# Tensor-engine warm-up matmuls at the start, and one matmul per group for the token-major transpose together with the gate logits

A Trainium2 kernel in raw Bass, reviewed for correctness before it was run.

## The reference

~~~python
import numpy as np
import jax
import jax.numpy as jnp
def _softmax(x, axis=-1):
    return jax.nn.softmax(x, axis=axis)
def _gelu(x):
    return jax.nn.gelu(x, approximate=True)
def _silu(x):
    return jax.nn.silu(x)
def _sigmoid(x):
    return jax.nn.sigmoid(x)
def _layernorm(x, axis=-1, eps=1e-05):
    m = jnp.mean(x, axis=axis, keepdims=True)
    v = jnp.var(x, axis=axis, keepdims=True)
    return (x - m) / jnp.sqrt(v + eps)
def _scatter_add(tgt, idx, src, axis=0):
    return tgt.at[idx].add(src)
def _segment_sum(src, seg, n):
    return jax.ops.segment_sum(src, seg, n)
kernel_name = 'mk_metaformer_d1_conv_nchw512_r4_29a44b'
def setup_inputs(seed: int=0):
    np.random.seed(seed)
    _w = jnp.asarray
    def _rec_inputs():
        import jax
        import jax.numpy as jnp
        _gk = jax.random.key(seed)
        x = -0.0003482 + 1 * jax.random.normal(jax.random.fold_in(_gk, 1), (4, 128, 24, 24), jnp.float32)
        return x
    x = _rec_inputs()
    def _L0_conv_setup():
        import jax, jax.numpy as jnp
        import numpy as np
        HEADS = 8
        DIM = 128
        SCALE = (DIM // HEADS) ** (-0.5)
        key = jax.random.key(seed)
        k1, k2, k3, k4 = jax.random.split(key, 4)
        B, C, H, W = (4, DIM, 24, 24)
        x = jax.random.normal(k1, (B, C, H, W), dtype=jnp.float32)
        w_qkv = jax.random.normal(k2, (3 * DIM, DIM), dtype=jnp.float32) * DIM ** (-0.5)
        w_out = jax.random.normal(k3, (DIM, DIM), dtype=jnp.float32) * DIM ** (-0.5)
        b_out = jax.random.normal(k4, (DIM,), dtype=jnp.float32) * 0.01
        return {'x': x, 'w_qkv': w_qkv, 'w_out': w_out, 'b_out': b_out}
    _L0_conv_all = _L0_conv_setup()
    _L0_conv_in = {k: v for k, v in _L0_conv_all.items() if k in ('w_qkv', 'w_out', 'b_out')}
    del _L0_conv_all
    def _L0_ffn_setup():
        import jax, jax.numpy as jnp
        import numpy as np
        K = 2
        key = jax.random.key(seed)
        k1, k2, k3, k4 = jax.random.split(key, 4)
        B, L, D, H, E = (8, 256, 128, 256, 16)
        x = jax.random.normal(k1, (B, L, D), dtype=jnp.float32)
        W_gate = jax.random.normal(k2, (D, E), dtype=jnp.float32) * 0.02
        W1 = jax.random.normal(k3, (E, D, H), dtype=jnp.float32) * 0.02
        W2 = jax.random.normal(k4, (E, H, D), dtype=jnp.float32) * 0.02
        return {'x': x, 'W_gate': W_gate, 'W1': W1, 'W2': W2}
    _L0_ffn_all = _L0_ffn_setup()
    _L0_ffn_in = {k: v for k, v in _L0_ffn_all.items() if k in ('W_gate', 'W1', 'W2')}
    del _L0_ffn_all
    return {'x': x, 'L0_conv_w_qkv': _L0_conv_in['w_qkv'], 'L0_conv_w_out': _L0_conv_in['w_out'], 'L0_conv_b_out': _L0_conv_in['b_out'], 'L0_ffn_W_gate': _L0_ffn_in['W_gate'], 'L0_ffn_W1': _L0_ffn_in['W1'], 'L0_ffn_W2': _L0_ffn_in['W2']}
def reference(x, L0_conv_w_qkv, L0_conv_w_out, L0_conv_b_out, L0_ffn_W_gate, L0_ffn_W1, L0_ffn_W2):
    import jax
    import jax.numpy as jnp
    def _L0_conv_ref(x, w_qkv, w_out, b_out):
        import jax, jax.numpy as jnp
        import numpy as np
        HEADS = 8
        DIM = 128
        SCALE = (DIM // HEADS) ** (-0.5)
        b, c, h, w = x.shape
        heads = HEADS
        d = c // heads
        qkv = jnp.einsum('bchw,oc->bohw', x, w_qkv)
        qkv = qkv.reshape(b, 3, heads, d, h, w)
        qkv = jnp.transpose(qkv, (1, 0, 2, 4, 5, 3))
        q, k, v = (qkv[0], qkv[1], qkv[2])
        dots = jnp.einsum('bhxid,bhxjd->bhxij', q, k) * SCALE
        attn = jax.nn.softmax(dots, axis=-1)
        out = jnp.einsum('bhxij,bhxjd->bhxid', attn, v)
        out = jnp.transpose(out, (0, 1, 4, 2, 3)).reshape(b, heads * d, h, w)
        out = jnp.einsum('bchw,oc->bohw', out, w_out) + b_out[None, :, None, None]
        return out
    def _L0_ffn_ref(x, W_gate, W1, W2):
        import jax, jax.numpy as jnp
        import numpy as np
        K = 2
        B, L, D = x.shape
        E = W_gate.shape[1]
        xf = x.reshape(-1, D)
        T = xf.shape[0]
        probs = jax.nn.softmax(xf @ W_gate, axis=-1)
        top_g, top_i = jax.lax.top_k(probs, K)
        gates = jnp.zeros((T, E), dtype=x.dtype).at[jnp.arange(T)[:, None], top_i].set(top_g)
        def step(y, params):
            W1e, W2e, ge = params
            h = jax.nn.gelu(xf @ W1e, approximate=False)
            return (y + ge[:, None] * (h @ W2e), None)
        y0 = jnp.zeros((T, D), dtype=x.dtype)
        y, _ = jax.lax.scan(step, y0, (W1, W2, gates.T))
        return y.reshape(B, L, D)
    def _gn(v, G=32, eps=1e-05):
        B_, C_, H_, W_ = v.shape
        g = v.reshape(B_, G, C_ // G, H_, W_)
        m = jnp.mean(g, axis=(2, 3, 4), keepdims=True)
        s = jnp.var(g, axis=(2, 3, 4), keepdims=True)
        return ((g - m) / jnp.sqrt(s + eps)).reshape(v.shape)
    def _ln_c(v, eps=1e-06):
        m = jnp.mean(v, axis=1, keepdims=True)
        s = jnp.var(v, axis=1, keepdims=True)
        return (v - m) / jnp.sqrt(s + eps)
    def _ln_t(v, eps=1e-05):
        m = jnp.mean(v, axis=-1, keepdims=True)
        s = jnp.var(v, axis=-1, keepdims=True)
        return (v - m) / jnp.sqrt(s + eps)
    def _to_tokens(v):
        B_, C_, H_, W_ = v.shape
        return v.reshape(B_, C_, H_ * W_).transpose(0, 2, 1)
    def _from_tokens(t, like):
        B_, C_, H_, W_ = like.shape
        return t.transpose(0, 2, 1).reshape(B_, C_, H_, W_)
    x = x + _L0_conv_ref(_ln_c(x), L0_conv_w_qkv, L0_conv_w_out, L0_conv_b_out)
    t = _to_tokens(x)
    t = t + _L0_ffn_ref(_ln_t(t), L0_ffn_W_gate, L0_ffn_W1, L0_ffn_W2)
    x = _from_tokens(t, x)
    return x
_drawn_inputs = setup_inputs
def setup_inputs(seed=0):
    import zlib
    import numpy as np
    out = dict(_drawn_inputs(seed))
    spreads = {}
    factors = {'L0_conv_b_out': 5.786, 'L0_ffn_W_gate': 8.0, 'L0_ffn_W1': 8.0, 'L0_ffn_W2': 8.0}
    for name, (base, spread) in spreads.items():
        noise = np.random.default_rng([zlib.crc32(name.encode()), seed]).standard_normal(out[name].shape)
        drawn = base * np.exp(spread * noise) if base else spread * noise
        out[name] = jnp.asarray(drawn.astype(out[name].dtype))
    for name, factor in factors.items():
        out[name] = (out[name] * factor).astype(out[name].dtype)
    return out
~~~

## The kernel before

This version passed the check below.

Parts that the change does not touch are left out, as marked.

~~~python
from contextlib import ExitStack
import numpy as np
import concourse.bass as bass
from concourse import mybir
F32 = mybir.dt.float32
BF16 = mybir.dt.bfloat16
I32 = mybir.dt.int32
U32 = mybir.dt.uint32
ALU = mybir.AluOpType
ACT = mybir.ActivationFunctionType
AX = mybir.AxisListType
P = 128
B, C, H, W = 4, 128, 24, 24
HEADS = 8
HD = C // HEADS
SCALE = HD ** -0.5
E = 16
HID = 256
NHALF = HID // P
EPS_C = 1e-6
EPS_T = 1e-5
TOK = B * H * W
RG = 4
WP = 32
GT = RG * W
NG = 3
CT = NG * GT
CR = NG * RG
NCH = TOK // CT
HF = 2
HQ = HEADS // HF
NP = HEADS // 2
TOPK = 2
TS = 128
CAP = TOK + TS
RW = C + 4
ID, GATE = C, C + 1
NT = (TOPK * TOK + E * (TS - 1)) // TS + 1
XB = 8
WB = 4
HEAD = NT % XB
LOOPS = NT // XB - 1
YROWS = TOPK * TOK
IN_RANGE = "clamped where the tile table is worked out"
SKIP = 8192
def build(nc, x, w_qkv, w_out, b_out, w_gate, w1, w2, out):
    x_v = x.rearrange("b c h w -> c b (h w)")
    out_v = out.rearrange("b c h w -> c b (h w)")
    slots = nc.dram_tensor("slots", (E * CAP, RW), F32, kind="Internal").ap()
    y_rows = nc.dram_tensor("y_rows", (YROWS, C), F32, kind="Internal").ap()
    ctx = ExitStack()
    with ctx:
        def sb(name, shape, dt=F32):
            return ctx.enter_context(nc.sbuf_tensor(name, shape, dt))
        def sem(name):
            return ctx.enter_context(nc.semaphore(name))
        x_sb = sb("x_sb", [P, TOK])
        t_sb = sb("t_sb", [P, TOK])
        wqkv_sb = sb("wqkv_sb", [P, 3, C])
        wout_sb = sb("wout_sb", [P, C])
        wT = sb("wT", [P, 4, C])
        bo = sb("bo", [P, 1])
        wg = sb("wg", [P, E])
        wgc = sb("wgc", [P, E])
        w_sb = sb("w_sb", [P, E, HID + NHALF * C])
        ident = sb("ident", [P, P])
        cmat = sb("cmat", [P, P])
        avg = sb("avg", [P, P])
        tri = sb("tri", [GT, GT], BF16)
        ones = sb("ones", [GT, P], BF16)
        hmask = sb("hmask", [P, HEADS])
        kmask = sb("kmask", [P, HQ])
        hscale = sb("hscale", [P, HF, HQ])
        pmask = sb("pmask", [P, 2])
        iota_e = sb("iota_e", [P, E])
        ebase = sb("ebase", [P, E])
        ids = sb("ids", [GT, TOPK, NG])
        chunk_step = sb("chunk_step", [GT, TOPK, NG])
        zero_c = sb("zero_c", [P, 1])
        eps_c = sb("eps_c", [P, 1])
        eps_t = sb("eps_t", [P, 1])
        lnv = sb("lnv", [P, CT])
        lnv2 = sb("lnv2", [GT, NG])
        pad_rows = sb("pad_rows", [P, RW])
        padid = sb("padid", [P, 1])
        sq = [sb(f"sq{i}", [P, CT]) for i in range(2)]
        rstd = sb("rstd", [P, CT])
        xn = [sb(f"xn{i}", [P, CR * WP]) for i in range(2)]
        qs = [sb(f"qs{i}", [P, CR * WP]) for i in range(2)]
        km = [sb(f"km{i}", [P, HQ, CT]) for i in range(2)]
        vs = [sb(f"vs{i}", [P, NG * C]) for i in range(2)]
        mx = sb("mx", [P, HF * NG * HQ])
        den = sb("den", [P, HF * NG * HQ])
        rden = sb("rden", [P, HF * NG * HQ])
        es = [sb(f"es{i}", [P, HF * NG * HQ, W]) for i in range(2)]
        ex = [sb(f"ex{i}", [P, HF * NG * HQ, WP]) for i in range(2)]
        exT = [sb(f"exT{i}", [P, HF * NG * HQ, WP]) for i in range(2)]
        av0 = sb("av0", [P, CT])
        o_sb = [sb(f"o_sb{i}", [P, CT]) for i in range(2)]
        tc = [sb(f"tc{i}", [P, CT]) for i in range(2)]
        bst = sb("bst", [GT, NG, 6])
        bmv = sb("bmv", [GT, NG, 2])
        rstd2 = sb("rstd2", [GT, NG])
        rows = [sb(f"rows{i}", [GT, TOPK, NG, RW]) for i in range(2)]
        lg = sb("lg", [GT, NG, E])
        m8 = sb("m8", [GT, NG, 8])
        i8 = sb("i8", [GT, NG, 8], U32)
        idx = sb("idx", [GT, TOPK, NG])
        nm0 = sb("nm0", [GT, NG])
        dm = sb("dm", [GT, NG])
        junk = sb("junk", [GT, NG, E])
        tl_sb = sb("tl_sb", [GT, NG * C + NG * E])
        esum = sb("esum", [GT, NG])
        e2 = sb("e2", [GT, NG])
        oh = sb("oh", [GT, TOPK, NG * E])
        mt = sb("mt", [GT, NG, E], BF16)
        msum = sb("msum", [GT, E])
        macc = sb("macc", [GT, E])
        maccb = sb("maccb", [GT, E], BF16)
        posb = sb("posb", [GT, NG * E])
        prod = sb("prod", [GT, TOPK, NG * E])
        destf = sb("destf", [GT, TOPK * NG])
        dest = [sb(f"dest{i}", [GT, TOPK * NG], U32) for i in range(2)]
        rg = sb("rg", [GT, NG])
        iota_t = sb("iota_t", [P, NT])
        iota_p = sb("iota_p", [P, 1])
        cnt = sb("cnt", [P, E])
        nt_i = sb("nt_i", [P, E], I32)
        nt_f = sb("nt_f", [P, E])
        ct_f = sb("ct_f", [P, E])
        one_e = sb("one_e", [P, E])
        past = sb("past", [P, NT, E + 1])
        tw = sb("tw", [P, NT, E])
        first = sb("first", [P, NT])
        c_t = sb("c_t", [P, NT])
        e_t = sb("e_t", [P, NT])
        j128 = sb("j128", [P, NT])
        start = sb("start", [P, NT])
        skip = sb("skip", [P, NT])
        e_c = sb("e_c", [P, NT])
        rowoff = sb("rowoff", [P, NT], I32)
        woff = sb("woff", [P, NT], I32)
        we = [sb(f"we{i}", [P, HID + NHALF * C]) for i in range(WB)]
        xs = [sb(f"xs{i}", [P, RW]) for i in range(XB)]
        xT = [sb(f"xT{i}", [P, TS]) for i in range(2)]
        hT = [sb(f"hT{i}", [P, NHALF, TS]) for i in range(2)]
        y_sb = [sb(f"y_sb{i}", [P, C]) for i in range(XB)]
        ret = [sb(f"ret{i}", [P, 1], U32) for i in range(XB)]
        gate = [sb(f"gate{i}", [P, 1]) for i in range(XB)]
        NY = TOK // P
        FB = 4
        YB = [(m, min(m + FB, NY)) for m in range(0, NY, FB)]
        yk = sb("yk", [P, TOPK, NY * C])
        ysum = sb("ysum", [P, NY * C])
        fin = x_sb
        ps = ctx.enter_context(nc.psum_tensor("ps", [P, 8 * 512], F32))
        def bank(i, n=512, p=P):
            return ps[0:p, i * 512:i * 512 + n]
        XC_Q, VAR_K, S0, AV0, V_B, PJ_B, TR_B, POS_B = 0, 1, 2, 4, 4, 5, 6, 7
        TL = ps[0:GT, TR_B * 512:TR_B * 512 + NG * (C + E)]
        LG = TL[:, NG * C:]
        POS = ps[0:GT, POS_B * 512:POS_B * 512 + NG * E]
        CNT = ps[0:P, POS_B * 512 + 64:POS_B * 512 + 64 + E]
        s_view = ps[:, S0 * 512:(S0 + 2) * 512].rearrange("p (f n) -> p f n", f=HF)[:, :, 0:NG * HQ * W] \
            .rearrange("p f (a j) -> p f a j", j=W)
        av_view = ps[:, AV0 * 512:(AV0 + 4) * 512].rearrange("p (r n) -> p r n", r=RG)[:, :, 0:2 * NG * W] \
            .rearrange("p r (a n) -> p r a n", a=2)
        s_cst = sem("s_cst")
        s_cstv = sem("s_cstv")
        s_free = sem("s_free")
        s_carrier = sem("s_carrier")
        s_masks = sem("s_masks")
        s_xin = [sem(f"s_xin{i}") for i in range(2)]
        s_win = sem("s_win")
        s_wl = sem("s_wl")
        s_pre = sem("s_pre")
        s_wtp = sem("s_wtp")
        s_wt = sem("s_wt")
        s_v = sem("s_v")
        s_xc = sem("s_xc")
        s_sq = sem("s_sq")
        s_var = sem("s_var")
        s_xn = sem("s_xn")
        s_qp = sem("s_qp")
        s_kp = sem("s_kp")
        s_q = sem("s_q")
        s_km = sem("s_km")
        s_vp = sem("s_vp")
        s_vs = sem("s_vs")
        s_s = sem("s_s")
        s_sub = sem("s_sub")
        s_e = sem("s_e")
        s_et = sem("s_et")
        s_av = sem("s_av")
        s_av0 = sem("s_av0")
        s_o = sem("s_o")
        s_pj = sem("s_pj")
# ... lines 198 to 228 left out
        s_rs, s_mx, s_den, s_rden, s_nrm, s_bst, s_bmv, s_rs2, s_lgs, s_m8, s_i8, s_idx, s_oh, s_ms, s_ma, \
            s_pr, s_df, s_rg, s_ids, s_lnv, s_lnv2 = [sem(f"s_{k}") for k in (
                "rs", "mx", "den", "rden", "nrm", "bst", "bmv", "rs2", "lgs", "m8", "i8", "idx", "oh", "ms",
                "ma", "pr", "df", "rg", "ids", "lnv", "lnv2")]
        NCST = 12
        CREDIT = 1
        TPI = 2
# ... lines 236 to 256 left out
        def _(sp):
# ... lines 258 to 262 left out
            sp.dma_start(x_sb[:, TOK // B:].rearrange("c (b n) -> c b n", b=B - 1),
                         x_v[:, 1:, :]).then_inc(s_xin[1], 16)
            sp.wait_ge(s_cstv, 2)
            sp.dma_start(slots.rearrange("(e p) w -> p e w", e=E)[0:TS, :, :],
                         pad_rows[:, :].unsqueeze(1).broadcast_to([P, E, RW])).then_inc(s_pre, 16)
# ... lines 268 to 308 left out
        def _(pool):
# ... lines 310 to 312 left out
            g.memset(chunk_step[:, :, :], float(CT))
            g.memset(ident[:, :], 0.0).then_inc(s_cst, 1)
            g.memset(tri[:, :], 0.0).then_inc(s_cst, 1)
            g.memset(hmask[:, :], 1.0).then_inc(s_cst, 1)
            pool.wait_ge(s_cst, 3)
            g.affine_select(out=ident[:, :], in_=ident[:, :], compare_op=ALU.not_equal, fill=1.0,
                            base=0, pattern=[[-1, P]], channel_multiplier=1).then_inc(s_cst, 1)
            g.affine_select(out=tri[:, :], in_=tri[:, :], compare_op=ALU.is_ge, fill=1.0,
# ... lines 321 to 324 left out
            g.affine_select(out=hmask[:, :], in_=hmask[:, :], compare_op=ALU.is_ge, fill=0.0,
                            base=HD - 1, pattern=[[HD, HEADS]], channel_multiplier=-1).then_inc(s_cst, 1)
            exact = dict(allow_small_or_imprecise_dtypes=True)
            g.iota(iota_e[:, :], pattern=[[1, E]], base=0, channel_multiplier=0, **exact).then_inc(s_cst, 1)
            g.iota(ebase[:, :], pattern=[[CAP, E]], base=0, channel_multiplier=0, **exact).then_inc(s_cst, 1)
# ... lines 330 to 334 left out
            def step(n, c):
# ... lines 336 to 340 left out
                if has(m):
                    pool.wait_ge(s_rows, m + 1)
                    pool.sem_inc(s_carrier, 1)
                    g.tensor_copy(rows[o][:, 1, :, 0:C], rows[o][:, 0, :, 0:C]).then_inc(s_rows2, 1)
                    pool.wait_ge(s_rows2, m + 1)
                    pool.wait_ge(s_meta, m + 1)
                    g.tensor_tensor(ids[:, :, :], ids[:, :, :], chunk_step[:, :, :], ALU.add).then_inc(s_ids, 1)
                    for k in range(TOPK):
                        for gr in range(NG):
                            g.indirect_dma_start(
                                out=slots[:, :],
                                out_offset=bass.IndirectOffsetOnAxis(
                                    ap=dest[o][:, k * NG + gr:k * NG + gr + 1], axis=0),
                                in_=rows[o][:, k, gr, :], in_offset=None).then_inc(s_scat[o], 16)
            steps(pool, step)
            step(NCH, NCH % 2)
# ... lines 357 to 366 left out
        def _(act):
# ... lines 368 to 374 left out
            act.wait_ge(s_wtp, 1)
            a.activation(wT[:, :, :], bank(1).rearrange("p (a c) -> p a c", a=4), ACT.Copy).then_inc(s_wt, 1)
            act.wait_ge(s_wtp, 2)
            a.activation(wgc[:, :], bank(0, E), ACT.Copy).then_inc(s_wt, 1)
            def squares(k, c):
                act.wait_ge(s_xc, k + 1)
                a.activation(sq[c][:, :], bank(XC_Q, CT), ACT.Square).then_inc(s_sq, 1)
            def channel_rstd(k):
                act.wait_ge(s_var, k + 1)
                if not isinstance(k, int) or k > 0:
                    act.wait_ge(s_xn, k)
                a.activation(lnv[:, :], bank(VAR_K, CT), ACT.Ln, bias=eps_c[:, 0:1]).then_inc(s_lnv, 1)
                act.wait_ge(s_lnv, k + 1)
                a.activation(rstd[:, :], lnv[:, :], ACT.Exp, scale=-0.5).then_inc(s_rs, 1)
            def queries(k, c):
                act.wait_ge(s_qp, k + 1)
                a.activation(qs[c][:, :].rearrange("p (a w) -> p a w", w=WP)[:, :, 0:W],
                             bank(XC_Q, CT).rearrange("p (a w) -> p a w", w=W), ACT.Copy).then_inc(s_q, 1)
            def masked_keys(k, c):
                act.wait_ge(s_kp, k + 1)
                for hq in range(HQ):
                    last = a.activation(km[c][:, hq, :], bank(VAR_K, CT), ACT.Identity,
                                        bias=zero_c[:, 0:1], scale=kmask[:, hq:hq + 1])
                last.then_inc(s_km, 1)
            def values(k, c):
                act.wait_ge(s_vp, k + 1)
                a.activation(vs[c][:, :], bank(V_B, NG * C), ACT.Copy).then_inc(s_vs, 1)
            def exps(k, c):
                act.wait_ge(s_sub, k + 1)
# ... lines 404 to 408 left out
            def token_rows(n):
                act.wait_ge(s_lg, n + 1)
                a.activation(tl_sb[:, :], TL, ACT.Copy).then_inc(s_tl, 1)
            def token_rstd(m):
                act.wait_ge(s_bmv, m + 1)
# ... lines 414 to 416 left out
            def gate_exps(m):
                act.wait_ge(s_m0, m + 1)
                for gr in range(NG):
                    a.activation(junk[:, gr, :], lg[:, gr, :], ACT.Exp, bias=nm0[:, gr:gr + 1],
                                 accum_out=esum[:, gr:gr + 1])
                a.activation(e2[:, :], dm[:, :], ACT.Exp).then_inc(s_gx, 1)
            def step(n, c):
# ... lines 424 to 441 left out
                if has(n):
                    token_rows(n)
            act.wait_ge(s_cstv, 2)
            squares(0, 0)
            channel_rstd(0)
            queries(0, 0)
            masked_keys(0, 0)
            squares(1, 1)
            values(0, 0)
            channel_rstd(1)
            exps(0, 0)
            queries(1, 1)
            masked_keys(1, 1)
            values(1, 1)
            squares(2, 0)
            channel_rstd(2)
            steps(act, step)
            step(NCH, NCH % 2)
            def take_xT(i, j):
                act.wait_ge(s_trx, i * XB + j + 1)
                a.activation(xT[j % 2][:, :], bank(j % 2, TS), ACT.Copy).then_inc(s_xT, 1)
            def gelu(i, j):
                act.wait_ge(s_h, i * XB + j + 1)
                a.activation(hT[j % 2][:, :, :].rearrange("p f s -> p (f s)"), bank(2 + j % 2, HID),
                             ACT.Gelu).then_inc(s_g, 1)
            def tile(i, j):
                last = isinstance(i, int)
                if not last or j + 2 < NT:
                    take_xT(i, j + 2)
                if not last or j + 1 < NT:
                    gelu(i, j + 1)
            take_xT(0, 0)
            take_xT(0, 1)
            gelu(0, 0)
            tiles(act, tile)
        @block.vector
        def _(dve):
            v = nc.vector
            for free in (s_pb, s_macc):
                dve.sem_inc(free, CREDIT)
            v.memset(zero_c[:, :], 0.0)
            v.memset(eps_c[:, :], EPS_C)
            v.memset(eps_t[:, :], EPS_T)
            v.memset(pad_rows[:, :], 0.0).then_inc(s_cstv, 1)
            dve.wait_ge(s_cstv, 1)
            v.memset(pad_rows[:, ID:ID + 1].bitcast(I32), SKIP)
            v.memset(avg[:, :], 1.0 / C)
            v.memset(ones[:, :], 1.0)
            v.memset(one_e[:, :], 1.0)
            v.memset(macc[:, :], 0.0)
            v.memset(maccb[:, :], 0.0)
            v.memset(past[:, :, 0:1], 1.0)
            for c in range(2):
                v.memset(xn[c][:, :], 0.0)
                v.memset(qs[c][:, :], 0.0)
                v.memset(ex[c][:, :, :], 0.0)
                v.memset(rows[c][:, :, :, C:], 0.0)
            dve.wait_ge(s_cst, NCST)
            for f in range(HF):
                v.tensor_scalar(hscale[:, f, :], hmask[:, f * HQ:(f + 1) * HQ], SCALE, None,
                                ALU.mult).then_inc(s_masks, 1)
            v.tensor_reduce(pmask[:, :], hmask[:, :].rearrange("c (p a) -> c a p", a=2), AX.X,
                            ALU.add).then_inc(s_masks, 1)
            dve.wait_ge(s_masks, 3)
            v.tensor_tensor(kmask[:, :], hscale[:, 0, :], hscale[:, 1, :], ALU.add)
            v.tensor_scalar(cmat[:, :], ident[:, :], -1.0 / C, None, ALU.add).then_inc(s_cstv, 1)
            def layer_norm(k, c):
                dve.wait_ge(s_rs, k + 1)
                v.tensor_tensor(xn[c][:, :].rearrange("p (a w) -> p a w", w=WP)[:, :, 0:W],
                                bank(XC_Q, CT).rearrange("p (a w) -> p a w", w=W),
                                rstd[:, :].rearrange("p (a w) -> p a w", w=W), ALU.mult).then_inc(s_xn, 1)
            NS = HF * NG * HQ
            def row_max(k, c):
                dve.wait_ge(s_s, k + 1)
                v.tensor_reduce(mx[:, :].rearrange("p (f a) -> p f a", f=HF), s_view, AX.X,
                                ALU.max).then_inc(s_mx, 1)
                dve.wait_ge(s_mx, k + 1)
                v.tensor_tensor(es[c][:, :, :].rearrange("p (f a) j -> p f a j", f=HF), s_view,
                                mx[:, :].rearrange("p (f a) -> p f a", f=HF).unsqueeze(3)
                                .broadcast_to([P, HF, NG * HQ, W]), ALU.subtract).then_inc(s_sub, 1)
            def row_sum(k, c):
                dve.wait_ge(s_e, k + 1)
                v.tensor_reduce(den[:, :], ex[c][:, :, 0:W], AX.X, ALU.add).then_inc(s_den, 1)
                dve.wait_ge(s_den, k + 1)
                v.reciprocal(rden[:, :], den[:, :]).then_inc(s_rden, 1)
            def normalise(k, c):
                dve.wait_ge(s_rden, k + 1)
                v.tensor_tensor(ex[c][:, :, 0:W], ex[c][:, :, 0:W],
                                rden[:, :].unsqueeze(2).broadcast_to([P, NS, W]), ALU.mult).then_inc(s_nrm, 1)
            def turn(k, c):
                dve.wait_ge(s_nrm, k + 1)
                v.transpose(exT[c][:, :, :].rearrange("p a w -> p (a w)"),
                            ex[c][:, :, :].rearrange("p a w -> p (a w)")).then_inc(s_et, 1)
            def attn_out(n, c):
                dve.wait_ge(s_av0, n + 1)
                v.scalar_tensor_tensor(o_sb[c][:, :].rearrange("p (r n) -> p r n", r=RG), av_view[:, :, 1, :],
                                       pmask[:, 1:2], av0[:, :].rearrange("p (r n) -> p r n", r=RG),
                                       ALU.mult, ALU.add).then_inc(s_o, 1)
            def residual(n, c):
                dve.wait_ge(s_pj, n + 1)
                if not isinstance(n, int) or n >= 2:
                    dve.wait_ge(s_tcp, n - 1 + CREDIT)
                v.scalar_tensor_tensor(tc[c][:, :], bank(PJ_B, CT), bo[:, 0:1], x_sb[:, bass.ds(n * CT, CT)],
                                       ALU.add, ALU.add).then_inc(s_t, 1)
            def token_stats(m):
                dve.wait_ge(s_tl, m + 1)
                for gr in range(NG):
                    last = v.bn_stats(bst[:, gr, :], tl_sb[:, gr * C:(gr + 1) * C])
                last.then_inc(s_bst, 1)
                dve.wait_ge(s_win, 64)
                dve.wait_ge(s_bst, m + 1)
                for gr in range(NG):
                    last = v.bn_aggr(bmv[:, gr, :], bst[:, gr, :])
                last.then_inc(s_bmv, 1)
            def normed_rows(m, c):
                dve.wait_ge(s_bmv, m + 1)
                dve.wait_ge(s_rs2, m + 1)
                dve.wait_ge(s_free, m + 1)
                for gr in range(NG):
                    last = v.tensor_scalar(rows[c][:, 0, gr, 0:C], tl_sb[:, gr * C:(gr + 1) * C],
                                           bmv[:, gr, 0:1], rstd2[:, gr:gr + 1], ALU.subtract, ALU.mult)
                last.then_inc(s_rows, 1)
            def top2(m):
                v.tensor_tensor(lg[:, :, :], tl_sb[:, NG * C:].rearrange("p (g e) -> p g e", g=NG),
                                rstd2[:, :].unsqueeze(2).broadcast_to([GT, NG, E]), ALU.mult).then_inc(s_lgs, 1)
                dve.wait_ge(s_win, 64)
                dve.wait_ge(s_lgs, m + 1)
                for gr in range(NG):
                    last = v.max(m8[:, gr, :], lg[:, gr, :])
                last.then_inc(s_m8, 1)
                dve.wait_ge(s_win, 64)
                dve.wait_ge(s_m8, m + 1)
                for gr in range(NG):
                    last = v.max_index(i8[:, gr, :], m8[:, gr, :], lg[:, gr, :])
                last.then_inc(s_i8, 1)
                v.tensor_tensor(dm[:, :], m8[:, :, 1], m8[:, :, 0], ALU.subtract)
                v.tensor_scalar(nm0[:, :], m8[:, :, 0], -1.0, None, ALU.mult).then_inc(s_m0, 1)
                dve.wait_ge(s_i8, m + 1)
                v.tensor_copy(idx[:, :, :], i8[:, :, 0:TOPK].rearrange("p g k -> p k g")).then_inc(s_idx, 1)
                dve.wait_ge(s_idx, m + 1)
                v.tensor_tensor(oh[:, :, :].rearrange("p k (g e) -> p (k g) e", e=E),
                                iota_e[0:GT, :].unsqueeze(1).broadcast_to([GT, TOPK * NG, E]),
                                idx[:, :, :].rearrange("p k g -> p (k g)").unsqueeze(2)
                                .broadcast_to([GT, TOPK * NG, E]), ALU.is_equal).then_inc(s_oh, 1)
                dve.wait_ge(s_oh, m + 1)
                v.tensor_tensor(mt[:, :, :].rearrange("p g e -> p (g e)"), oh[:, 0, :], oh[:, 1, :],
                                ALU.add).then_inc(s_mt, 1)
            def slot_rows(m, c):
                dve.wait_ge(s_mt, m + 1)
                v.tensor_reduce(msum[:, :], mt[:, :, :].rearrange("p g e -> p e g"), AX.X,
                                ALU.add).then_inc(s_ms, 1)
                dve.wait_ge(s_pos, m + 1)
                v.tensor_tensor(posb[:, :].rearrange("p (g e) -> p g e", g=NG),
                                POS.rearrange("p (g e) -> p g e", g=NG),
                                ebase[0:GT, :].unsqueeze(1).broadcast_to([GT, NG, E]), ALU.add).then_inc(s_pb, 1)
                dve.wait_ge(s_ms, m + 1)
                v.tensor_tensor(macc[:, :], macc[:, :], msum[:, :], ALU.add).then_inc(s_ma, 1)
                dve.wait_ge(s_pb, m + 1 + CREDIT)
                v.tensor_tensor(prod[:, :, :], oh[:, :, :], posb[:, :].unsqueeze(1)
                                .broadcast_to([GT, TOPK, NG * E]), ALU.mult).then_inc(s_pr, 1)
# ... lines 602 to 611 left out
                dve.wait_ge(s_ids, m + CREDIT)
                v.tensor_copy(rows[c][:, :, :, ID].bitcast(U32), ids[:, :, :])
                dve.wait_ge(s_rg, m + 1)
                v.tensor_copy(rows[c][:, 0, :, GATE], rg[:, :])
                v.tensor_tensor(rows[c][:, 1, :, GATE], rg[:, :], e2[:, :], ALU.mult).then_inc(s_meta, 1)
            def step(n, c):
                o = 1 - c
# ... lines 619 to 697 left out
                    woff[0:1, bass.ds(t, n)], engines=(dve.engine,), min_val=0,
                    max_val=(E - 1) * (HID + NHALF * C), skip_runtime_bounds_check_because=IN_RANGE)[1]
            def tile(i, j, off):
                b = j % XB
                if off is not None:
                    ahead(off, i, j + 2)
                dve.wait_ge(s_yp, i * XB + j + 1)
                v.tensor_scalar(y_sb[b][:, :], bank(6 + j % 2, C), gate[b][:, :], None,
                                ALU.mult).then_inc(s_y, 1)
            dve.wait_ge(s_wl, 16 * (1 + NHALF))
            w_flat = w_sb[:, :, :].rearrange("p e n -> p (e n)")
            offs = expert_offsets(0, HEAD + 2)
            ahead(offs[0], 0, 0)
            ahead(offs[1], 0, 1)
            for j in range(HEAD):
                tile(0, j, offs[j + 2])
            with dve.Fori(0, LOOPS) as i:
                for j0 in range(HEAD, HEAD + XB, 4):
                    for j, off in enumerate(expert_offsets(i * XB + j0 + 2, 4)):
                        tile(i, j0 + j, off)
            t0 = HEAD + LOOPS * XB
            for j0 in range(t0, NT, 4):
                offs = expert_offsets(j0 + 2, min(4, NT - j0 - 2))
                for j in range(4):
                    tile(0, j0 + j, offs[j] if j < len(offs) else None)
            for b, (n0, n1) in enumerate(YB):
                dve.wait_ge(s_yk[b], 16 * TOPK)
                v.tensor_tensor(ysum[:, n0 * C:n1 * C], yk[:, 0, n0 * C:n1 * C], yk[:, 1, n0 * C:n1 * C],
                                ALU.add).then_inc(s_ys, 1)
            for b, (n0, n1) in enumerate(YB):
                dve.wait_ge(s_yt, b + 1)
                v.tensor_tensor(fin[:, n0 * P:n1 * P], ps[:, n0 * P:n1 * P], t_sb[:, n0 * P:n1 * P],
                                ALU.add).then_inc(s_fin, 1)
        @block.tensor
        def _(pe):
            mm = nc.tensor.matmul
            pe.wait_ge(s_cst, NCST)
            pe.wait_ge(s_win, 64)
            for k in range(3):
                nc.tensor.transpose(ps[:, 512 + k * C:512 + (k + 1) * C], wqkv_sb[:, k, :], ident[:, :])
            nc.tensor.transpose(ps[:, 512 + 3 * C:512 + 4 * C], wout_sb[:, :], ident[:, :]).then_inc(s_wtp, 1)
            pe.wait_ge(s_cstv, 2)
            mm(bank(0, E), cmat[:, :], wg[:, :], start=True, stop=True).then_inc(s_wtp, 1)
            pe.wait_ge(s_wt, 2)
            pe.wait_ge(s_xin[0], 16)
            def centre(k):
                if not isinstance(k, int) or k > 0:
                    pe.wait_ge(s_q, k)
                mm(bank(XC_Q, CT), cmat[:, :], x_sb[:, bass.ds(k * CT, CT)], start=True,
                   stop=True).then_inc(s_xc, 1)
            def variance(k, c):
                pe.wait_ge(s_sq, k + 1)
                if not isinstance(k, int) or k > 0:
                    pe.wait_ge(s_km, k)
                mm(bank(VAR_K, CT), avg[:, :], sq[c][:, :], start=True, stop=True).then_inc(s_var, 1)
            def query_proj(k, c):
                pe.wait_ge(s_xn, k + 1)
                mm(bank(XC_Q, CT), wT[:, 0, :], xn[c][:, :].rearrange("p (a w) -> p a w", w=WP)[:, :, 0:W],
                   start=True, stop=True).then_inc(s_qp, 1)
            def key_proj(k, c):
                mm(bank(VAR_K, CT), wT[:, 1, :], xn[c][:, :].rearrange("p (a w) -> p a w", w=WP)[:, :, 0:W],
                   start=True, stop=True).then_inc(s_kp, 1)
            def value_rows(k, c):
                if isinstance(k, int) and k == 1:
                    pe.wait_ge(s_vs, 1)
                elif not isinstance(k, int) or k > 1:
                    pe.wait_ge(s_o, k - 1)
                for gr in range(NG):
                    last = mm(ps[:, V_B * 512 + gr * C:V_B * 512 + (gr + 1) * C], xn[c][:, gr * P:(gr + 1) * P],
                              wT[:, 2, :], start=True, stop=True)
                last.then_inc(s_vp, 1)
            def scores(k, c):
                if not isinstance(k, int) or k > 0:
                    pe.wait_ge(s_sub, k)
                pe.wait_ge(s_q, k + 1)
                pe.wait_ge(s_km, k + 1)
                pe.sem_inc(s_carrier, 1)
                for gr in range(NG):
                    for r in range(RG):
                        row = gr * RG + r
                        for f in range(HF):
                            col = (S0 + f) * 512 + gr * HQ * W
                            last = mm(ps[r * 32:(r + 1) * 32, col:col + HQ * W],
                                      qs[c][f * 64:(f + 1) * 64, row * WP:(row + 1) * WP],
                                      km[c][f * 64:(f + 1) * 64, :, row * W:(row + 1) * W],
                                      start=True, stop=True)
                last.then_inc(s_s, 1)
            def attend_ready(n):
                pe.wait_ge(s_vs, n + 2 if has(n + 1) else n + 1)
                if not isinstance(n, int) or n > 0:
                    pe.wait_ge(s_tl, n)
                    pe.wait_ge(s_pb, n - 1 + CREDIT)
                pe.wait_ge(s_et, n + 1)
                pe.sem_inc(s_carrier, 1)
            def attend(n, c, gr):
                for p in range(NP):
                    for r in range(RG):
                        a0 = (2 * p // HQ) * NG * HQ + gr * HQ + 2 * p % HQ
                        out_ap = av_view[p * 32:(p + 1) * 32, r, :, gr * W:(gr + 1) * W]
                        last = mm(out_ap, vs[c][r * 32:(r + 1) * 32, gr * C + p * 32:gr * C + (p + 1) * 32],
                                  exT[c][r * 32:(r + 1) * 32, a0:a0 + 2, 0:W], start=True, stop=True)
                if gr == NG - 1:
                    last.then_inc(s_av, 1)
            def out_proj(n, c):
                pe.wait_ge(s_o, n + 1)
                mm(bank(PJ_B, CT), wT[:, 3, :],
                   o_sb[c][:, :].rearrange("p (r g i) -> p g r i", r=RG, g=NG), start=True, stop=True).then_inc(s_pj, 1)
            def token_major(n, c):
                pe.wait_ge(s_t, n + 1)
                for gr in range(NG):
                    nc.tensor.transpose(TL[:, gr * C:(gr + 1) * C], tc[c][:, gr * GT:(gr + 1) * GT], ident[:, :])
                for gr in range(NG):
                    last = mm(LG[:, gr * E:(gr + 1) * E], tc[c][:, gr * GT:(gr + 1) * GT], wgc[:, :],
                              start=True, stop=True)
                last.then_inc(s_lg, 1)
            def places(m):
                pe.wait_ge(s_macc, m + CREDIT)
                pe.wait_ge(s_mt, m + 1)
                for gr in range(NG):
                    col = POS[:, gr * E:(gr + 1) * E]
                    mm(col, ones[:, 0:GT], maccb[:, :], start=True, stop=False)
                    for before in range(gr):
                        mm(col, ones[:, 0:GT], mt[:, before, :], start=False, stop=False)
                    last = mm(col, tri[:, :], mt[:, gr, :], start=False, stop=True)
                last.then_inc(s_pos, 1)
            def step(n, c):
                o = 1 - c
                if has(n + 1):
                    scores(n + 1, o)
                if has(n + 2):
                    query_proj(n + 2, c)
                if has(n):
                    attend_ready(n)
                    attend(n, c, 0)
                if has(n + 2):
                    key_proj(n + 2, c)
                if has(n):
                    attend(n, c, 1)
                if has(n + 3):
                    centre(n + 3)
                if has(n):
                    attend(n, c, 2)
                if has(n + 3):
                    variance(n + 3, o)
                if has(n):
                    out_proj(n, c)
                if has(n - 1):
                    places(n - 1)
                if has(n + 2):
                    value_rows(n + 2, c)
# ... lines 848 to 865 left out
            pe.wait_ge(s_macc, NCH + CREDIT)
            mm(CNT, ones[:, :], maccb[:, :], start=True, stop=True).then_inc(s_cnt, 1)
            def rows_T(i, j):
                pe.wait_ge(s_ld[j % XB], used(i, j))
                nc.tensor.transpose(bank(j % 2, TS), xs[j % XB][:, 0:C], ident[:, :]).then_inc(s_trx, 1)
            def hidden(i, j):
                pe.wait_ge(s_we, i * XB + j + 1)
                pe.wait_ge(s_xT, i * XB + j + 1)
                for f in range(NHALF):
                    last = mm(ps[:, (2 + j % 2) * 512 + f * TS:(2 + j % 2) * 512 + (f + 1) * TS],
                              we[j % WB][:, f * P:(f + 1) * P], xT[j % 2][:, :], start=True, stop=True)
                last.then_inc(s_h, 1)
            def outputs(i, j):
# ... lines 879 to 881 left out
                for f in range(NHALF):
                    last = mm(bank(6 + j % 2, C), hT[j % 2][:, f, :],
                              we[j % WB][:, HID + f * C:HID + (f + 1) * C], start=(f == 0), stop=(f == NHALF - 1))
                last.then_inc(s_yp, 1)
# ... lines 886 to 897 left out
            for b, (n0, n1) in enumerate(YB):
                pe.wait_ge(s_ys, b + 1)
                for m in range(n0, n1):
                    last = nc.tensor.transpose(ps[:, m * P:(m + 1) * P], ysum[:, m * C:(m + 1) * C], ident[:, :])
                last.then_inc(s_yt, 1)
_INS = ["x", "L0_conv_w_qkv", "L0_conv_w_out", "L0_conv_b_out", "L0_ffn_W_gate", "L0_ffn_W1", "L0_ffn_W2"]
def kernel(**inputs):
# ... lines 905 to 908 left out
    for name in _INS:
        a = np.ascontiguousarray(inputs[name])
        arrays[f"in_{name}"] = a
        args.append(nc.dram_tensor(f"in_{name}", a.shape, mybir.dt.from_np(a.dtype), kind="ExternalInput").ap())
    out = nc.dram_tensor("out_x", (B, C, H, W), F32, kind="ExternalOutput").ap()
# ... lines 914 to 917 left out
~~~

## The change

The change keeps the tensor engine busy with zero matmuls while constants and weights arrive, so that its clock is already up when the real work starts. It also stores the identity and the centred gate weights side by side in `id_wg`. One matmul per group of 96 tokens against that operand then gives both the transposed rows and the 16 gate logits, replacing three transposes and three small matmuls per chunk. The readers of `tl_sb` follow the new layout of `C + E` columns per group.

~~~diff
--- before.py
+++ after.py
@@ -40,8 +40,9 @@
 WB = 4
 HEAD = NT % XB
 LOOPS = NT // XB - 1
 YROWS = TOPK * TOK
+WARM = 40
 IN_RANGE = "clamped where the tile table is worked out"
 SKIP = 8192
 def build(nc, x, w_qkv, w_out, b_out, w_gate, w1, w2, out):
     x_v = x.rearrange("b c h w -> c b (h w)")
@@ -60,11 +61,11 @@
         wout_sb = sb("wout_sb", [P, C])
         wT = sb("wT", [P, 4, C])
         bo = sb("bo", [P, 1])
         wg = sb("wg", [P, E])
-        wgc = sb("wgc", [P, E])
         w_sb = sb("w_sb", [P, E, HID + NHALF * C])
-        ident = sb("ident", [P, P])
+        id_wg = sb("id_wg", [P, P + E])
+        ident, wgc = id_wg[:, 0:P], id_wg[:, P:]
         cmat = sb("cmat", [P, P])
         avg = sb("avg", [P, P])
         tri = sb("tri", [GT, GT], BF16)
         ones = sb("ones", [GT, P], BF16)
@@ -80,8 +81,9 @@
         eps_c = sb("eps_c", [P, 1])
         eps_t = sb("eps_t", [P, 1])
         lnv = sb("lnv", [P, CT])
         lnv2 = sb("lnv2", [GT, NG])
+        zeros = sb("zeros", [P, 512], BF16)
         pad_rows = sb("pad_rows", [P, RW])
         padid = sb("padid", [P, 1])
         sq = [sb(f"sq{i}", [P, CT]) for i in range(2)]
         rstd = sb("rstd", [P, CT])
@@ -108,9 +110,9 @@
         idx = sb("idx", [GT, TOPK, NG])
         nm0 = sb("nm0", [GT, NG])
         dm = sb("dm", [GT, NG])
         junk = sb("junk", [GT, NG, E])
-        tl_sb = sb("tl_sb", [GT, NG * C + NG * E])
+        tl_sb = sb("tl_sb", [GT, NG * (C + E)])
         esum = sb("esum", [GT, NG])
         e2 = sb("e2", [GT, NG])
         oh = sb("oh", [GT, TOPK, NG * E])
         mt = sb("mt", [GT, NG, E], BF16)
@@ -157,9 +159,8 @@
         def bank(i, n=512, p=P):
             return ps[0:p, i * 512:i * 512 + n]
         XC_Q, VAR_K, S0, AV0, V_B, PJ_B, TR_B, POS_B = 0, 1, 2, 4, 4, 5, 6, 7
         TL = ps[0:GT, TR_B * 512:TR_B * 512 + NG * (C + E)]
-        LG = TL[:, NG * C:]
         POS = ps[0:GT, POS_B * 512:POS_B * 512 + NG * E]
         CNT = ps[0:P, POS_B * 512 + 64:POS_B * 512 + 64 + E]
         s_view = ps[:, S0 * 512:(S0 + 2) * 512].rearrange("p (f n) -> p f n", f=HF)[:, :, 0:NG * HQ * W] \
             .rearrange("p f (a j) -> p f a j", j=W)
@@ -481,8 +482,9 @@
                 dve.sem_inc(free, CREDIT)
             v.memset(zero_c[:, :], 0.0)
             v.memset(eps_c[:, :], EPS_C)
             v.memset(eps_t[:, :], EPS_T)
+            v.memset(zeros[:, :], 0.0)
             v.memset(pad_rows[:, :], 0.0).then_inc(s_cstv, 1)
             dve.wait_ge(s_cstv, 1)
             v.memset(pad_rows[:, ID:ID + 1].bitcast(I32), SKIP)
             v.memset(avg[:, :], 1.0 / C)
@@ -545,9 +547,9 @@
                                        ALU.add, ALU.add).then_inc(s_t, 1)
             def token_stats(m):
                 dve.wait_ge(s_tl, m + 1)
                 for gr in range(NG):
-                    last = v.bn_stats(bst[:, gr, :], tl_sb[:, gr * C:(gr + 1) * C])
+                    last = v.bn_stats(bst[:, gr, :], tl_sb[:, gr * (C + E):gr * (C + E) + C])
                 last.then_inc(s_bst, 1)
                 dve.wait_ge(s_win, 64)
                 dve.wait_ge(s_bst, m + 1)
                 for gr in range(NG):
@@ -557,13 +559,13 @@
                 dve.wait_ge(s_bmv, m + 1)
                 dve.wait_ge(s_rs2, m + 1)
                 dve.wait_ge(s_free, m + 1)
                 for gr in range(NG):
-                    last = v.tensor_scalar(rows[c][:, 0, gr, 0:C], tl_sb[:, gr * C:(gr + 1) * C],
+                    last = v.tensor_scalar(rows[c][:, 0, gr, 0:C], tl_sb[:, gr * (C + E):gr * (C + E) + C],
                                            bmv[:, gr, 0:1], rstd2[:, gr:gr + 1], ALU.subtract, ALU.mult)
                 last.then_inc(s_rows, 1)
             def top2(m):
-                v.tensor_tensor(lg[:, :, :], tl_sb[:, NG * C:].rearrange("p (g e) -> p g e", g=NG),
+                v.tensor_tensor(lg[:, :, :], tl_sb[:, :].rearrange("p (g e) -> p g e", g=NG)[:, :, C:],
                                 rstd2[:, :].unsqueeze(2).broadcast_to([GT, NG, E]), ALU.mult).then_inc(s_lgs, 1)
                 dve.wait_ge(s_win, 64)
                 dve.wait_ge(s_lgs, m + 1)
                 for gr in range(NG):
@@ -730,8 +732,11 @@
                                 ALU.add).then_inc(s_fin, 1)
         @block.tensor
         def _(pe):
             mm = nc.tensor.matmul
+            pe.wait_ge(s_cstv, 1)
+            for _ in range(WARM):
+                mm(bank(7), zeros[:, 0:P], zeros[:, :], start=True, stop=True)
             pe.wait_ge(s_cst, NCST)
             pe.wait_ge(s_win, 64)
             for k in range(3):
                 nc.tensor.transpose(ps[:, 512 + k * C:512 + (k + 1) * C], wqkv_sb[:, k, :], ident[:, :])
@@ -804,12 +809,10 @@
                    o_sb[c][:, :].rearrange("p (r g i) -> p g r i", r=RG, g=NG), start=True, stop=True).then_inc(s_pj, 1)
             def token_major(n, c):
                 pe.wait_ge(s_t, n + 1)
                 for gr in range(NG):
-                    nc.tensor.transpose(TL[:, gr * C:(gr + 1) * C], tc[c][:, gr * GT:(gr + 1) * GT], ident[:, :])
-                for gr in range(NG):
-                    last = mm(LG[:, gr * E:(gr + 1) * E], tc[c][:, gr * GT:(gr + 1) * GT], wgc[:, :],
-                              start=True, stop=True)
+                    last = mm(TL[:, gr * (C + E):(gr + 1) * (C + E)], tc[c][:, gr * GT:(gr + 1) * GT],
+                              id_wg[:, :], start=True, stop=True)
                 last.then_inc(s_lg, 1)
             def places(m):
                 pe.wait_ge(s_macc, m + CREDIT)
                 pe.wait_ge(s_mt, m + 1)
~~~

## The check

The check is the build for the chip, then a run in the instruction-level simulator with its race detector on. The run must end, and the outputs must be finite and agree with the reference within bounds. The ways it can end:

A. it passes
B. a data race: two accesses to the same memory (SBUF, PSUM or DRAM) that nothing orders, a PSUM bank conflict among them
C. a semaphore race: a wait that different increments can meet, or an increment or clear that is not ordered with a wait and can change what the wait sees
D. deadlock or hang: instructions wait on each other for ever, whether the build finds the cycle, the simulator stops, or the run times out
E. NaN or inf turns up in an output or on the way
F. wrong values: finite, but they differ from the reference by more than the check allows
G. a read of memory that was never written or still holds another tile's data, or an access out of bounds
H. the build refuses the kernel: no space, an operand or instruction that the hardware rules do not allow, or a check of the builder such as low-precision accumulation
I. the chip stops the program with an error

## The review, before the run

**Warm-up operand.** DVE writes `zeros` just before `v.memset(pad_rows[:, :], 0.0).then_inc(s_cstv, 1)`, and the tensor engine waits with `pe.wait_ge(s_cstv, 1)`. The increment sits on the later memset of the same engine. The kernel already relies on this pattern, for example `last.then_inc(s_bst, 1)` after three `bn_stats`.

DVE reaches that increment with no dependence on PE, so there is no cycle. Only DVE raises `s_cstv`, to 1 and then 2, so the wait has one meaning. The later waits for 2 are unaffected.

**Warm-up destination.** Forty matmuls write all of bank 7 with `start=True, stop=True`. This place deserves the least trust, because nothing separates these writes to the same bytes.
- They run on one engine, and the Trainium skill's PSUM page says matmuls complete in program order.
- `places` and `outputs` already issue consecutive matmuls to one address with no wait between them.
- Other users of bank 7 are the attention output (`AV0` spans banks 4 to 7), `POS`, `CNT` and the tile outputs of `outputs` (`bank(6 + j % 2, C)`). Each comes after `s_wtp`, the ACT copies and `pe.wait_ge(s_wt, 2)`, so no ACT or DVE access overlaps the warm-up.
- The stationary operand is [128,128], the moving operand [128,512] and the output 512 fp32, exactly one bank. bf16 into fp32 PSUM is already used with `ones` and `tri`.

**Shared tensor `id_wg`.** Pool writes columns 0..127 under `s_cst`, and ACT writes columns 128..143 under `s_wt`. Both are awaited by PE before `token_major`, so the full read of `id_wg[:, :]` sees no unwritten byte.

Even if the two halves were treated as one range, the order holds. DVE's `cmat` read of `ident` precedes `s_cstv` = 2. That precedes the PE matmul that raises `s_wtp` to 2, and ACT writes `wgc` only after it. The early PE transposes are complete by then too. Slicing a view again, as `ident[:, :]` does, is already done with `POS` and `TL`.

**The fused matmul.** The stationary operand `tc[c][:, gr*GT:(gr+1)*GT]` is [128,96], the moving operand is [128,144] and the output is [96,144]. Offsets are 0, 144 and 288, ending at 432, which is inside bank 6.

Each group is a single closed matmul on its own columns. The bit clearing by the next `start=True` therefore loses no partial sum. The old logit matmuls cleared the same bank in the same way.

Bank 6 also carries attention output. `pe.wait_ge(s_t, n + 1)` comes after `s_pj`, `s_o` and `s_av0`, so that output has been read. The next `attend_ready` still waits for `s_tl`.

**Readers of the new layout.** The ACT copy moves all 432 columns from `TL` to `tl_sb`, with equal shapes.
- `bn_stats` and `normed_rows` read `gr * (C + E)` to `+ C`, which is the row part.
- `top2` views `(g e)` with `g=NG`, so the inner size is 144, and takes `[:, :, C:]`, giving [96,3,16]. This matches `lg` and the broadcast `rstd2`.
- `LG` has no remaining use in the shown code. The set of `tl_sb` readers is the same, so the reuse waits are as sufficient as before.

**Counts.** `s_lg` still rises once per chunk on the last matmul, and `NCST` increments are unchanged. The warm-up matmuls raise nothing.

**Numerics.** Multiplying by one and adding zeros returns the finite fp32 value. The logits are the same product as before, so top-2 choices do not move.

**Space.** `id_wg` equals the two tensors it replaces, and `zeros` adds 1 KiB per partition. The total is about 172 KB, below the roughly 208 KiB that the skill's SBUF page calls usable.

Chances: A 93%, B 3%, C 0.5%, D 0.5%, E 0.5%, F 1%, G 0.5%, H 1%, I 0%.

Forecast: A

## The result

The version passed the check.

## Which parts matter

Each of these was run through the same check:

- the change without its part at lines 485 to 549 (from `v.memset(pad_rows[:, :], 0.0).then_inc(s_cstv, 1)`) of the kernel before: read memory that it had not written, or went out of bounds ("RuntimeError: Attempt to read data for sbuf tensor zeros (id: 32) accessed memory that's uninitialized")

## Why

**The warm-up operand.** The tensor engine reads `zeros` before any other of its work. DVE writes it in `v.memset(zeros[:, :], 0.0)`, directly ahead of `v.memset(pad_rows[:, :], 0.0).then_inc(s_cstv, 1)`. The tensor engine waits in `pe.wait_ge(s_cstv, 1)`, so it relies on an increment on the next memset of the same engine to cover the first one. The passing run shows that the race detector accepts this.

The run without the change's part at lines 485 to 549 shows that the memset is needed. It stopped with "Attempt to read data for sbuf tensor zeros (id: 32) accessed memory that's uninitialized". No kernel result uses the warm-up products; the fault there is the read itself. Dropping the wait would leave the read unordered with the memset (not run).

**Bank 7.** Forty matmuls overwrite the same 512 columns, all on one engine and all closed with `start=True, stop=True`. Later users of the bank on the tensor engine follow in its program order. In the code shown, DVE reads `POS` and the tile outputs there after `s_pos` and `s_yp`, which those later matmuls raise, and the attention output after `s_av0`, whose increment is in a part left out. The warm-up itself raises nothing, so no count moves. Put in the middle of the chunk loop without waits, the same burst could overwrite attention output or `POS` before they are read (not run).

**The shared operand.** `id_wg` is written in two disjoint parts: columns 0 to 127 by Pool, awaited through `pe.wait_ge(s_cst, NCST)`, and columns 128 to 143 by ACT, awaited through `pe.wait_ge(s_wt, 2)`. Both waits precede `token_major`, so its read of `id_wg[:, :]` finds all 144 columns written.

**The fused output.** Each group writes `C + E` = 144 columns, at offsets 0, 144 and 288. The last ends at 432, inside the 512 columns of bank 6. By the skill's PSUM page, a `first_mm` matmul clears status bits over the whole bank, on the quadrants it writes, but leaves the data outside its own output alone. Each group is one complete matmul, so no open sum is lost. `s_lg` still rises once per chunk.

**The readers.** All three were moved to the new stride. A slip here would give wrong values without a shape error. With the old `tl_sb[:, NG * C:]`, `top2` would take columns 384 to 431. Group 2 starts at 288, so those are its channels 96 to 127 followed by its own logits. There are still 48 columns, and the old view would accept them. With the old stride in `bn_stats`, group 1 would start at column 128, on group 0's logits. Neither slip was run separately.

**What stays open.** The part left out held both the `zeros` memset and the `bn_stats` index. The run stopped at `zeros`, so it says nothing about the index. No run removed the wait, moved the burst or kept the old `top2` slice. The rows now pass through an ordinary fp32 matmul with the identity instead of a transpose. The pass shows agreement within the bounds, not bit equality. By arithmetic such a matmul would also spread an inf or NaN in one channel over the token's whole row, since 0 times inf is NaN; nothing shown says whether the transpose does (not run).

## On a chip

The pass says nothing about the clock that the warm-up aims at: the skill's TensorE page puts the release after about 3.4 µs of sustained activity and the return to half rate after a comparable idle window, and nothing shown measures whether the wait for weights exceeds it. How closely the chip's fp32 matmul by the identity returns its input is also open; nothing shown settles it.

## The review in hindsight

The forecast was right. The deciding steps were the order of the `zeros` memset, the `s_cstv` increment and the tensor engine's wait, together with the check of every reader of `tl_sb` against a group width of 144. The left-out run bears on the first of these only in showing that the memset is needed: without it the check fails at exactly that read.

The choice of bank 7 as the least trusted place was reasonable, and program order on one engine closed it.

One step claimed more than it showed: "Multiplying by one and adding zeros returns the finite fp32 value." That is arithmetic, not a statement about how the tensor engine treats fp32 operands. The conclusion that "top-2 choices do not move" does not need it, because the logit columns were an fp32 matmul on the same operands before the change.

## What to carry to other kernels

A warm-up or dummy matmul still needs its operands written and awaited: here the results were thrown away, and the run without the memset failed all the same. When two outputs are packed into one buffer, list every reader and recompute its offset with numbers, because an old slice can keep its shape and pick other columns. Check too that the packed output stays within one PSUM bank and that each `start=True` there meets no open accumulation, since it clears the status bits over the whole bank on the quadrants it writes.
